# A change to a kernel

A Trainium2 kernel in raw Bass. Each change is traced through the code before it is run; then its result is given, and at the end why.

## The inputs

From the reference program:

~~~python
kernel_name = 'mk_vit_tower_d1_tok_img1024_r4_2f1231'
~~~

The reference program's inputs, by name, type and shape:

~~~text
x: float32 [16, 3, 96, 96]
L0_tok_W: float32 [256, 768]
L0_tok_b: float32 [256]
L0_tok_cls_token: float32 [1, 1, 256]
L0_tok_pos_embedding: float32 [1, 37, 256]
L0_attn_Wq: float32 [256, 1024]
L0_attn_Wk: float32 [256, 512]
L0_attn_Wv: float32 [256, 512]
L0_attn_Wo: float32 [1024, 256]
L0_ffn_shared_up: float32 [2, 128, 256]
L0_ffn_shared_down: float32 [2, 256, 128]
L0_ffn_routed_up: float32 [16, 128, 256]
L0_ffn_routed_down: float32 [16, 256, 128]
L0_ffn_router_w: float32 [16, 256]
~~~

## The kernel

This version passes the check below. Parts that the changes do not touch are left out, as marked.

~~~python
from contextlib import ExitStack
import concourse.bass as bass
from concourse import mybir
F32 = mybir.dt.float32
F32R = mybir.dt.float32r
BF16 = mybir.dt.bfloat16
ALU = mybir.AluOpType
ACT = mybir.ActivationFunctionType
AX_X = mybir.AxisListType.X
P = 128
IMAGES, PATCHES, TOKENS = 16, 36, 37
HALVES = 2
HT = IMAGES // HALVES * TOKENS
T = IMAGES * TOKENS
GROUPS = (3, 3, 2)
NG = HALVES * len(GROUPS)
GN = [g * TOKENS for g in GROUPS] * HALVES
G0 = [sum(GN[:g]) for g in range(NG)]
GMAX = max(GN)
TILES = -(-T // P)
TN = [min(P, T - i * P) for i in range(TILES)]
HID = 256
KH = HID // P
KP = 3 * 16 * 16 // P
D = 128
NH, NKV = 8, 4
ROPED = NH + NKV
QUAD = 4
# ... lines 29 to 35 stand in the diff
PADS = 4
MASKED = -1.0e30
EPS = 1e-5
QKV = (NH + 2 * NKV) * D
CHUNK = 512
SCALE = float(D) ** -0.5
def build(nc, xT, wpT, aux_w, aux_sel, w_qkv, w_o, w_ffn, w_r, cos_t, sin_t, ident_in, mask_in, gate_rows, out):
    outer = ExitStack()
    with outer:
        def sb(name, shape, dt=F32, scope=outer):
            return scope.enter_context(nc.sbuf_tensor(name, shape, dt))
        def sem(name):
            return outer.enter_context(nc.semaphore(name))
        aux_sb = sb("aux_sb", [P, HID])
        aux_parts = sb("aux_parts", [P, HID], F32R)
        aux_high = sb("aux_high", [P, HID], F32R)
        auxs_sb = sb("auxs_sb", [P, TOKENS])
        aux_pick = sb("aux_pick", [P, T], F32R)
        ident = sb("ident", [P, P])
        zeros = sb("zeros", [P, CHUNK], BF16)
# ... lines 56 to 60 left out
        wo_hi = sb("wo_hi", [P, NH, HID], F32R)
        wo_lo = sb("wo_lo", [P, NH, HID], F32R)
        wr_sb = sb("wr_sb", [P, KH, NROUTED])
        h = sb("h", [P, TILES, HID])
        hn = sb("hn", [P, 2, HID])
        hnT = sb("hnT", [P, KH, T])
        hnT_hi = sb("hnT_hi", [P, KH, T], F32R)
        hnT_lo = sb("hnT_lo", [P, KH, T], F32R)
        v_sb = sb("v_sb", [P, NG, NKV * D])
        stats = sb("stats", [P, 2 * TILES, 6])
        mv = sb("mv", [P, 2 * TILES, 2])
# ... lines 72 to 78 stand in the diff
        ssum = sb("ssum", [GMAX, NG, NH])
        sinv = sb("sinv", [GMAX, NG, NH])
        rmax = sb("rmax", [P, TILES])
        rsum = sb("rsum", [P, TILES])
        rinv = sb("rinv", [P, TILES])
        rlog = sb("rlog", [P, TILES, NROUTED])
# ... lines 85 to 88 left out
        gateT = sb("gateT", [NROUTED, T])
        early = ExitStack()
        x_sb = sb("x_sb", [P, KP, T], F32, early)
        wp_sb = sb("wp_sb", [P, KP, HID], F32, early)
        early.close()
        spread = ExitStack()
        gates = sb("gates", [P, NROUTED, T], F32, spread)
        spread.close()
        late = ExitStack()
        heads_hi = sb("heads_hi", [P, NH, T], F32R, late)
        heads_lo = sb("heads_lo", [P, NH, T], F32R, late)
        att = ExitStack()
# ... lines 101 to 112 stand in the diff
        wo_sb = sb("wo_sb", [P, NH, HID], F32, unsplit)
        unsplit.close()
        probs = sb("probs", [GMAX, 2, NH, GMAX], F32, att)
        probsT = sb("probsT", [GMAX, 2, NH, GMAX], F32, att)
        att.close()
        ffn = ExitStack()
# ... lines 119 to 124 left out
        yT = sb("yT", [P, KH, T], F32, ffn)
        ffn.close()
        late.close()
        bank = [outer.enter_context(nc.psum_tensor(f"bank{n}", [P, CHUNK], F32)) for n in range(8)]
        l_x = [sem(f"l_x{k}") for k in range(3)]
        l_later_x = [sem(f"l_later_x{n}") for n in range(3)]
        l_wp = [sem(f"l_wp{k}") for k in range(3)]
        l_aux = sem("l_aux")
        l_const = sem("l_const")
        l_qkv = [sem(f"l_qkv{c}") for c in range(QKV // CHUNK)]
        l_rope = sem("l_rope")
        l_wo = sem("l_wo")
# ... lines 137 to 141 left out
        c_pick = sem("c_pick")
        c_aux_high = sem("c_aux_high")
        c_aux = sem("c_aux")
        c_made = sem("c_made")
        qkv_hi_made = sem("qkv_hi_made")
        qkv_lo_made = sem("qkv_lo_made")
# ... lines 148 to 157 stand in the diff
        mv_made = sem("mv_made")
# ... lines 159 to 165 stand in the diff
        hnT_turned = sem("hnT_turned")
        hnT_kept = sem("hnT_kept")
        hi_made = sem("hi_made")
        lo_made = sem("lo_made")
        qk_made = sem("qk_made")
        qk_swapped = sem("qk_swapped")
# ... lines 172 to 174 left out
        v_made = sem("v_made")
# ... lines 176 to 214 left out
        y1_kept = sem("y1_kept")
        y_turned = sem("y_turned")
        out_made = sem("out_made")
        EXPERT_LOADS = [(a, a + 3) for a in range(0, NEXP, 3)]
        CHUNK_LOADS = [(0, 1), (1, 3), (3, KP)]
        GATE_LOADS = [(0, 1), (1, 2), (2, 4), (4, 10), (10, NROUTED)]
# ... lines 221 to 228 stand in the diff
            return 4 + n % 4 if n < ROPED else 4 + n % 2
        def rope_before(n):
            if n < ROPED:
                return n - 4 if n >= 4 else None
            return max(m for m in range(n) if rope_bank(m) == rope_bank(n))
        def tile(i):
            return slice(i * P, i * P + TN[i])
        def group(g):
            return slice(G0[g], G0[g] + GN[g])
        def half(b):
            return slice(b * HT, (b + 1) * HT)
        def tiles_with(t):
            return -(-t // P)
        def groups_with(t):
            return sum(G0[g] < t for g in range(NG))
        def quad(buf, g, c):
            return buf[0:GN[g], g % 2, QUAD * c:QUAD * c + QUAD, 0:GN[g]]
        def quad_bank(n, g, rows=None):
            return bank[n][0:rows or GN[g], 0:QUAD * GN[g]].rearrange("p (h t) -> p h t", h=QUAD)
        def per_head(buf, g, c):
            return buf[0:GN[g], g, QUAD * c:QUAD * c + QUAD].unsqueeze(2).broadcast_to([GN[g], QUAD, GN[g]])
        UNITS = [(e, b) for b in range(HALVES) for e in range(NSHARED)]
        UNITS += [(e, b) for e in range(NSHARED, NEXP) for b in range(HALVES)]
        NU = len(UNITS)
        def up_bank(u):
            return u % 2 if u < NSHARED * HALVES else u % 4
        def gated_before(u):
            return max(0, u - NSHARED * HALVES)
        def units_until(e):
            return max(u for u, (x, _) in enumerate(UNITS) if x == e) + 1
        def turned_bank(n):
            return bank[(2 if n < TILES else 4) + n % TILES % 2]
        def y_bank(b, m):
            return bank[(6, 4)[b] + m]
        block = outer.enter_context(nc.Block())
        @block.sync
        def _(sp):
            def load_projection(c):
                cs = slice(c * CHUNK, (c + 1) * CHUNK)
                sp.dma_start(wqkv_sb[:, :, cs], w_qkv[:, c, :, :]).then_inc(l_qkv[c], 16)
            for k, (c, d) in enumerate(CHUNK_LOADS):
                sp.dma_start(wp_sb[:, c:d, :], wpT[:, c:d, :]).then_inc(l_wp[k], 16)
            sp.dma_start(auxs_sb[:], aux_sel).then_inc(l_aux, 16)
            for n, (a, z) in enumerate(((P, 2 * P), (2 * P, 3 * P), (3 * P, T))):
                sp.dma_start(x_sb[:, :, a:z], xT[:, :, a:z]).then_inc(l_later_x[n], 16)
            sp.dma_start(ident[:], ident_in).then_inc(l_const, 16)
            load_projection(QKV_ORDER[0])
            sp.dma_start(mask_f[:], mask_in).then_inc(l_const, 16)
            load_projection(QKV_ORDER[1])
            sp.dma_start(cos_sb[:], cos_t).then_inc(l_rope, 16)
            sp.dma_start(sin_sb[:], sin_t).then_inc(l_rope, 16)
            for c in QKV_ORDER[2:]:
                load_projection(c)
            sp.dma_start(wo_sb[:], w_o).then_inc(l_wo, 16)
            sp.dma_start(wr_sb[:], w_r).then_inc(l_wr, 16)
            sp.wait_ge(qk_made, HALVES * ROPED)
            sp.wait_ge(v_made, NG)
# ... lines 286 to 290 left out
            for n, (a, z) in enumerate(GATE_LOADS):
                sp.dma_start(gates[:, a:z, :], gate_rows[a:z, :].unsqueeze(0).broadcast_to([P, z - a, T])).then_inc(l_gates[n], 16)
            for a, z in OUT_STORES:
                sp.wait_ge(out_made, z)
                rows = TN[z - 1]
                sp.dma_start(out[a * P:(z - 1) * P + rows, :].rearrange("(i p) c -> p i c", p=rows),
                             h[0:rows, a:z, :]).then_inc(s_out, 16)
# ... lines 298 to 317 stand in the diff
                pool.wait_ge(qk_swapped, n + 1)
                nc.gpsimd.tensor_tensor(swapped[:, n % 3, :], swapped[:, n % 3, :], sin_sb[:],
                                        ALU.mult).then_inc(qk_sin, 1)
            def normalise(g, c):
                pool.wait_ge(sc_exp, 2 * g + c + 1)
                pool.wait_ge(sc_inv, 2 * g + c + 1)
                nc.gpsimd.tensor_tensor(quad(probs, g, c), quad(probs, g, c), per_head(sinv, g, c),
                                        ALU.mult).then_inc(sc_norm, 1)
            def low_parts(e):
                pool.wait_ge(l_ffn[e // 3], 16)
                pool.wait_ge(exp_hi_made, e + 1)
                if e == 2:
                    pool.wait_ge(sc_made, 2 * NG)
# ... lines 331 to 343 stand in the diff
            normalise(0, 1)
            normalise(1, 0)
            for n in range(17, 20):
                sine(n)
            normalise(1, 1)
            sine(20)
            normalise(2, 0)
            sine(21)
            normalise(2, 1)
            sine(22)
            sine(23)
# ... lines 355 to 365 left out
        def _(act_e):
            for k, (c, d) in enumerate(CHUNK_LOADS):
                act_e.dma_start(x_sb[:, c:d, 0:P], xT[:, c:d, 0:P]).then_inc(l_x[k], 16)
            act_e.dma_start(aux_sb[:], aux_w).then_inc(l_aux, 16)
            def qkv_high(n):
                c = QKV_ORDER[n]
# ... lines 372 to 397 stand in the diff
                    act_e.wait_ge(qk_roped, n - 2)
                ps = bank[rope_bank(n)]
                nc.scalar.activation(swapped[0:64, n % 3, :], ps[64:128, 0:HT], ACT.Copy)
                nc.scalar.activation(swapped[64:128, n % 3, :], ps[0:64, 0:HT], ACT.Copy).then_inc(qk_swapped, 1)
            def keep_v(g):
                act_e.wait_ge(v_made, g + 1)
                nc.scalar.activation(v_sb[0:GN[g], g, :], bank[g % 2][0:GN[g], :], ACT.Copy).then_inc(v_kept, 1)
            def exps(g, c):
                act_e.wait_ge(sc_less, 2 * g + c + 1)
                nc.scalar.activation(quad(probs, g, c), quad(probs, g, c), ACT.Exp, scale=SCALE).then_inc(sc_exp, 1)
            def keep_pT(g, c):
                act_e.wait_ge(pT_turned, 2 * g + c + 1)
                if g >= 2:
                    act_e.wait_ge(pv_made, 2 * (g - 2) + c + 1)
                nc.scalar.activation(quad(probsT, g, c), quad_bank(6 + c, g), ACT.Copy).then_inc(pT_kept, 1)
            def heads_high(g, c):
                act_e.wait_ge(pv_made, 2 * g + c + 1)
                nc.scalar.activation(heads_hi[:, QUAD * c:QUAD * c + QUAD, group(g)], quad_bank(c, g, P),
                                     ACT.Copy).then_inc(pv_hi_kept, 1)
            def gelu(u):
                act_e.wait_ge(up_made, u + 1)
                if u >= ACT_RING:
                    act_e.wait_ge(act_lo_made, u - ACT_RING + 1)
                nc.scalar.activation(act[:, u % ACT_RING, :], bank[up_bank(u)][:, 0:HT], ACT.Gelu).then_inc(act_made, 1)
            def act_high(u):
                r = u % ACT_RING
                if u < NSHARED * HALVES:
                    act_e.wait_ge(act_made, u + 1)
                else:
                    act_e.wait_ge(act_gated, gated_before(u) + 1)
                if u >= ACT_RING:
                    act_e.wait_ge(y_made, u - ACT_RING + 1)
                nc.scalar.activation(act_hi[:, r, :], act[:, r, :], ACT.Copy).then_inc(act_hi_made, 1)
            def router_exp():
# ... lines 432 to 465 stand in the diff
            exps(0, 0)
            for n in range(11, 14):
                swap(n)
            keep_v(3)
            swap(14)
            exps(0, 1)
            keep_v(4)
            swap(15)
            swap(16)
            exps(1, 0)
            swap(17)
            keep_v(5)
            swap(18)
            exps(1, 1)
            swap(19)
            exps(2, 0)
            keep_pT(0, 0)
            swap(20)
# ... lines 484 to 487 left out
            swap(21)
            heads_high(0, 1)
            swap(22)
            keep_pT(1, 1)
            heads_high(1, 0)
            swap(23)
# ... lines 494 to 501 left out
            keep_pT(3, 1)
            heads_high(2, 1)
            exps(4, 1)
            heads_high(3, 0)
            inv_std(5)
            keep_pT(4, 0)
# ... lines 508 to 529 stand in the diff
            router_exp()
            act_high(1)
            gelu(2)
            act_high(2)
            gelu(3)
            gelu(4)
# ... lines 536 to 550 left out
            for u in range(12, NU):
                gelu(u)
                act_high(u - 1)
            act_high(NU - 1)
            for b in range(HALVES):
                act_e.wait_ge(y_made, NU - 1 + b)
# ... lines 557 to 614 stand in the diff
            def rope_add(n):
                b, head = rope_unit(n)
                dve.wait_ge(qk_cos, n + 1)
                dve.wait_ge(qk_sin, n + 1)
                nc.vector.tensor_tensor(qk[:, head, half(b)], qk[:, head, half(b)], swapped[:, n % 3, :],
                                        ALU.add).then_inc(qk_roped, 1)
# ... lines 621 to 626 left out
            def less_max(g, c):
                if g == 0 and c == 0:
                    dve.wait_ge(wo_lo_made, 1)
# ... lines 630 to 635 left out
                nc.vector.tensor_tensor(quad(probs, g, c), quad_bank(2 + c, g), per_head(smax, g, c),
                                        ALU.subtract).then_inc(sc_less, 1)
            def inv_sum(g, c):
                dve.wait_ge(sc_exp, 2 * g + c + 1)
                nc.vector.tensor_reduce(ssum[0:GN[g], g, QUAD * c:QUAD * c + QUAD], quad(probs, g, c),
                                        AX_X, ALU.add).then_inc(sc_sum, 1)
# ... lines 642 to 644 left out
            def heads_low(g, c):
                dve.wait_ge(pv_hi_kept, 2 * g + c + 1)
                hs = slice(QUAD * c, QUAD * c + QUAD)
                nc.vector.tensor_tensor(heads_lo[:, hs, group(g)], quad_bank(c, g, P),
                                        heads_hi[:, hs, group(g)].bitcast(F32), ALU.subtract).then_inc(pv_lo_kept, 1)
            def add_residual(i):
                dve.wait_ge(wo_made, i + 1)
                r = slice(0, TN[i])
                nc.vector.tensor_tensor(h[r, i, :], turned_bank(TILES + i)[r, 0:HID], h[r, i, :],
                                        ALU.add).then_inc(h_added, 1)
# ... lines 655 to 660 left out
            def router_less_max():
                logits = bank[2][0:P, 0:TILES * NROUTED].rearrange("p (i r) -> p i r", i=TILES)
# ... lines 663 to 666 left out
                nc.vector.tensor_tensor(rlog[:], logits, rmax[:].unsqueeze(2).broadcast_to(per_expert),
                                        ALU.subtract).then_inc(r_less, 1)
            def top_gates():
# ... lines 670 to 673 left out
                nc.vector.tensor_reduce(rsum[:], rexp[:, :, 0:NROUTED], AX_X, ALU.add).then_inc(r_sum, 1)
# ... lines 675 to 682 left out
                nc.vector.tensor_tensor(rlog[:], rexp[:, :, 0:NROUTED], rrest[:, :, 0:NROUTED],
                                        ALU.subtract).then_inc(r_kept, 1)
                dve.wait_ge(r_kept, 1)
                dve.wait_ge(r_inv, 1)
                nc.vector.tensor_tensor(gate[:], rlog[:], rinv[:].unsqueeze(2).broadcast_to(per_expert),
                                        ALU.mult).then_inc(r_gate, 1)
            def keep_gates():
                for n, (a, z) in enumerate(((0, CHUNK), (CHUNK, T))):
                    dve.wait_ge(g_turned, TILES)
                    nc.vector.tensor_copy(gateT[:, a:z], bank[3 - n][0:NROUTED, 0:z - a]).then_inc(g_kept, 1)
            def gated(u):
# ... lines 694 to 697 left out
                nc.vector.tensor_tensor(act[:, u % ACT_RING, :], act[:, u % ACT_RING, :],
                                        gates[:, e - NSHARED, half(b)], ALU.mult).then_inc(act_gated, 1)
            def act_low(u):
                r = u % ACT_RING
                dve.wait_ge(act_hi_made, u + 1)
                nc.vector.tensor_tensor(act_lo[:, r, :], act[:, r, :], act_hi[:, r, :].bitcast(F32),
                                        ALU.subtract).then_inc(act_lo_made, 1)
            def make_zeros():
                nc.vector.memset(zeros[:], 0.0).then_inc(zeros_made, 1)
            def split_added():
                dve.wait_ge(l_aux, 32)
                nc.vector.tensor_copy(aux_high[64:128, :], aux_sb[64:128, :]).then_inc(c_aux_high, 1)
                nc.vector.tensor_copy(aux_pick[:].rearrange("p (i t) -> p i t", t=TOKENS),
                                      auxs_sb[:].unsqueeze(1).broadcast_to([P, IMAGES, TOKENS])).then_inc(c_pick, 1)
                nc.vector.tensor_copy(aux_parts[0:64, :], aux_sb[0:64, :]).then_inc(c_aux, 1)
                dve.wait_ge(c_aux_high, 1)
                nc.vector.tensor_tensor(aux_parts[64:128, :], aux_sb[64:128, :], aux_high[64:128, :].bitcast(F32),
                                        ALU.subtract).then_inc(c_aux, 1)
            def constants(n):
                if n == 0:
                    dve.wait_ge(l_const, 32)
# ... lines 719 to 751 stand in the diff
            cosine(3)
            rope_add(2)
            cosine(4)
            rope_add(3)
# ... lines 756 to 768 stand in the diff
            less_max(0, 0)
            rope_add(8)
            rope_add(9)
            inv_sum(0, 0)
            cosine(11)
# ... lines 774 to 829 left out
            norm_apply(5)
            heads_low(3, 1)
            add_residual(1)
            less_max(5, 1)
            norm_stats(6)
            inv_sum(5, 1)
            zero_logits()
# ... lines 837 to 860 stand in the diff
            high_parts(3)
            act_low(1)
            act_low(2)
            keep_gates()
            act_low(3)
# ... lines 866 to 883 left out
            for u in range(12, NU):
                gated(u)
                act_low(u - 1)
                if u % HALVES == 1 and u // HALVES + 2 < NEXP:
                    high_parts(u // HALVES + 2)
            act_low(NU - 1)
            for b in range(HALVES):
                dve.wait_ge(y_made, NU - 1 + b)
                nc.vector.tensor_copy(yT[:, 1, half(b)], y_bank(b, 1)[:, 0:HT]).then_inc(y1_kept, 1)
            for i in range(TILES):
                dve.wait_ge(y_turned, i + 1)
                r = slice(0, TN[i])
                nc.vector.tensor_tensor(h[r, i, :], bank[i % 4][r, 0:HID], h[r, i, :],
                                        ALU.add).then_inc(out_made, 1)
        @block.tensor
        def _(pe):
            def three(ps, pairs, more=False):
                for n, (a_hi, a_lo, b_hi, b_lo) in enumerate(pairs):
                    for m, (a, b) in enumerate(((a_hi, b_hi), (a_hi, b_lo), (a_lo, b_hi))):
                        last = nc.tensor.matmul(ps, a, b, start=(n == 0 and m == 0),
                                                stop=(n == len(pairs) - 1 and m == 2 and not more))
                return last
            def warm_up():
                pe.wait_ge(zeros_made, 1)
# ... lines 908 to 923 stand in the diff
                            pe.wait_ge(l_wp[n], 16)
                            pe.wait_ge(l_x[n], 16)
                    nc.tensor.matmul(ps, x_sb[:, k, tile(i)], wp_sb[:, k, :], start=(k == 0), stop=False)
            def tokens_added(i):
# ... lines 928 to 934 stand in the diff
                if n == 0:
# ... lines 936 to 942 stand in the diff
                last.then_inc(hnT_turned, 1)
            def project(n):
                b, head = rope_unit(n)
                if n % ROPED == 0:
                    pe.wait_ge(lo_made, tiles_with((b + 1) * HT))
                if n < ROPED:
                    pe.wait_ge(qkv_lo_made, QKV_ORDER.index(head * D // CHUNK) + 1)
# ... lines 950 to 955 stand in the diff
                       for k in range(KH)]).then_inc(qk_made, 1)
            def values(g):
                pe.wait_ge(lo_made, tiles_with(G0[g] + GN[g]))
                if g == 0:
                    pe.wait_ge(qkv_lo_made, 4)
                if g >= 2:
                    pe.wait_ge(v_kept, g - 1)
                else:
                    pe.wait_ge(h_kept, TILES)
                vs = slice(ROPED * D, QKV)
                three(bank[g % 2][0:GN[g], :],
                      [(hnT_hi[:, k, group(g)], hnT_lo[:, k, group(g)], wqkv_hi[:, k, vs], wqkv_lo[:, k, vs])
                       for k in range(KH)]).then_inc(v_made, 1)
            def scores(g, c):
# ... lines 970 to 976 stand in the diff
                                 mask_b[0:GN[g], :, 0:GN[g]], start=True, stop=False, skip_group_check=True)
                for j in range(QUAD):
                    hd = QUAD * c + j
                    last = nc.tensor.matmul(bank[2 + c][0:GN[g], j * GN[g]:(j + 1) * GN[g]],
                                            qk[:, hd, group(g)], qk[:, NH + hd * NKV // NH, group(g)],
                                            start=False, stop=(j == QUAD - 1), skip_group_check=True)
                last.then_inc(sc_made, 1)
            def turn_probs(g, c):
# ... lines 985 to 987 left out
                else:
                    pe.wait_ge(qk_cos, ROPED)
                for j in range(QUAD):
                    last = nc.tensor.transpose(bank[6 + c][0:GN[g], j * GN[g]:(j + 1) * GN[g]],
# ... lines 992 to 994 left out
            def attend(g, c):
# ... lines 996 to 998 left out
                else:
                    pe.wait_ge(v_kept, NG)
                for j in range(2):
                    kv = 2 * c + j
                    last = nc.tensor.matmul(
                        bank[c][:, 2 * j * GN[g]:2 * (j + 1) * GN[g]].rearrange("p (h t) -> p h t", h=2),
                        v_sb[0:GN[g], g, kv * D:(kv + 1) * D],
                        probsT[0:GN[g], g % 2, 2 * kv:2 * kv + 2, 0:GN[g]], start=True, stop=True)
                last.then_inc(pv_made, 1)
            def project_out(i):
                pe.wait_ge(pv_lo_kept, 2 * groups_with(i * P + TN[i]))
                if i == 0:
# ... lines 1011 to 1017 stand in the diff
            def route(i):
# ... lines 1019 to 1025 stand in the diff
                last.then_inc(rl_made, 1)
            def turn_gates():
                pe.wait_ge(r_gate, 1)
                for i in range(TILES):
                    turned, at = (bank[3], i * P) if i * P < CHUNK else (bank[2], 0)
                    nc.tensor.transpose(turned[0:NROUTED, at:at + TN[i]], gate[0:TN[i], i, :],
                                        ident[0:TN[i], 0:TN[i]]).then_inc(g_turned, 1)
            def up(u):
# ... lines 1034 to 1036 left out
                pe.wait_ge(lo_made, TILES + tiles_with((b + 1) * HT))
                if u < 2:
                    pe.wait_ge(pv_lo_kept, 2 * NG)
                elif up_bank(u) < 2 or u >= 8:
# ... lines 1041 to 1043 left out
                three(bank[up_bank(u)][:, 0:HT],
                      [(exp_hi[:, s, k * P:(k + 1) * P], exp_lo[:, s, k * P:(k + 1) * P],
                        hnT_hi[:, k, half(b)], hnT_lo[:, k, half(b)]) for k in range(KH)]).then_inc(up_made, 1)
            def down(u):
                e, b = UNITS[u]
                s, r = e % SPLIT_RING, u % ACT_RING
                if e == 0:
# ... lines 1051 to 1057 stand in the diff
                    for n, (w, a) in enumerate(((exp_hi, act_hi), (exp_hi, act_lo), (exp_lo, act_hi))):
                        last = nc.tensor.matmul(y_bank(b, m)[:, 0:HT], w[:, s, ws], a[:, r, :],
                                                start=(e == 0 and n == 0), stop=(e == NEXP - 1 and n == 2))
                last.then_inc(y_made, 1)
            def turn_back(i):
                pe.wait_ge(y0_kept, 1 + (i * P + TN[i] > HT))
                pe.wait_ge(y1_kept, 1 + (i * P + TN[i] > HT))
# ... lines 1065 to 1068 left out
                for m in range(KH):
                    last = nc.tensor.transpose(bank[i % 4][0:TN[i], m * P:(m + 1) * P], yT[:, m, tile(i)], ident[:])
                last.then_inc(y_turned, 1)
            warm_up()
            tokens(0)
            tokens_added(0)
            tokens(1)
# ... lines 1076 to 1101 stand in the diff
            values(3)
            for n in range(11, 14):
                project(n)
            values(4)
            scores(0, 1)
            project(14)
            scores(1, 0)
            project(15)
            project(16)
            values(5)
            project(17)
# ... lines 1113 to 1115 left out
            project(18)
            project(19)
            turn_probs(0, 1)
            scores(2, 1)
            project(20)
            attend(0, 0)
            turn_probs(1, 0)
            project(21)
            turn_probs(1, 1)
            attend(0, 1)
            project(22)
            attend(1, 0)
            project(23)
# ... lines 1129 to 1148 left out
            turn_norm(5)
# ... lines 1150 to 1153 left out
            turn_norm(6)
# ... lines 1155 to 1157 left out
            turn_norm(7)
# ... lines 1159 to 1161 left out
            turn_norm(8)
# ... lines 1163 to 1165 left out
            turn_norm(9)
# ... lines 1167 to 1187 left out
def kernel(x, L0_tok_W, L0_tok_b, L0_tok_cls_token, L0_tok_pos_embedding, L0_attn_Wq, L0_attn_Wk, L0_attn_Wv,
# ... lines 1189 to 1195 left out
    px = px.reshape(KP, P, IMAGES, PATCHES)
    xT = np.zeros((KP, P, IMAGES, TOKENS), px.dtype)
    xT[:, :, :, 1:] = px
    xT = xT.reshape(KP, P, T).transpose(1, 0, 2)
    wpT = np.asarray(L0_tok_W).reshape(HID, KP, P).transpose(2, 1, 0)
    added = np.concatenate([np.asarray(L0_tok_pos_embedding)[0], np.asarray(L0_tok_b)[None],
                            np.asarray(L0_tok_cls_token)[0]])
    one = np.zeros((TOKENS + 2, TOKENS), np.float32)
    one[:TOKENS] = np.eye(TOKENS)
    one[TOKENS, 1:] = 1
    one[TOKENS + 1, 0] = 1
    aux_w = np.zeros((2, P // 2, HID), added.dtype)
    aux_w[:, :TOKENS + 2] = added
    aux_w = aux_w.reshape(P, HID)
    aux_sel = np.zeros((2, P // 2, TOKENS), np.float32)
    aux_sel[:, :TOKENS + 2] = one
    aux_sel = aux_sel.reshape(P, TOKENS)
    w_qkv = np.concatenate([np.asarray(L0_attn_Wq), np.asarray(L0_attn_Wk), np.asarray(L0_attn_Wv)], axis=1)
    w_qkv = w_qkv.reshape(KH, P, QKV // CHUNK, CHUNK).transpose(1, 2, 0, 3)
    w_o = np.asarray(L0_attn_Wo).reshape(NH, P, HID).transpose(1, 0, 2)
    ups = np.concatenate([np.asarray(L0_ffn_shared_up), np.asarray(L0_ffn_routed_up)])
    downs = np.concatenate([np.asarray(L0_ffn_shared_down), np.asarray(L0_ffn_routed_down)])
    ups = ups.reshape(NEXP, P, KH, P).transpose(3, 0, 2, 1).reshape(P, NEXP, KH * P)
    w_ffn = np.concatenate([ups, downs.transpose(2, 0, 1)], axis=2)
    w_r = np.asarray(L0_ffn_router_w).reshape(NROUTED, KH, P).transpose(2, 1, 0)
    inv_freq = (1.0 / 10000.0 ** (np.arange(0, D, 2, dtype=np.float32) / np.float32(D))).astype(np.float32)
    freqs = np.outer(np.arange(TOKENS, dtype=np.float32), inv_freq)
    emb = np.concatenate([freqs, freqs], axis=1).T
    sign = np.where(np.arange(D) < D // 2, -1.0, 1.0)[:, None]
    cos_t = np.tile(np.cos(emb), (1, IMAGES // HALVES))
    sin_t = np.tile(np.sin(emb) * sign, (1, IMAGES // HALVES))
# ... lines 1227 to 1238 left out
    gate_rows = nc.dram_tensor("gate_rows", (NROUTED, T), F32, kind="Internal").ap()
    out = nc.dram_tensor("out", (T, HID), F32, kind="ExternalOutput").ap()
    build(nc, *args, gate_rows, out)
    got = run_bass_kernel_spmd(nc, [arrays], core_ids=[0]).results[0]["out"]
    return got.reshape(IMAGES, TOKENS, HID)
~~~

## The check

Each version is built for the chip and then run in the instruction-level simulator with its race detector on. The run must end, and the outputs must be finite and agree with the reference within bounds. A version can fail by a data race, a semaphore race, a deadlock, NaN or inf, wrong values, a read of memory that it has not written, or a refusal by the build. The simulator fills memory that was never written with NaN and refuses most reads of bytes that still belong to an earlier tile. The race detector takes semaphore waits and drains, with what follows from them, as order. Queue order serves between TensorE's matmuls and transposes, except in the row-tile case below; on another engine it does not order a compute instruction's write after an earlier compute instruction's read, whatever the distance. It also counts as data races, when nothing orders them, two engines on one PSUM bank and 32-partition quadrant, reads included; two matmuls from different row tiles of one tiling mode into one bank and quadrant; and two Pool instructions in which different Q7 cores both read or both write the same 16 partitions, the cores being counted from each operand's start partition. A wait on an engine's compute instruction covers its earlier compute instructions. Most reads of SBUF or PSUM bytes last written under another tensor's name are refused, padding included.

## Change 1, to the kernel above

~~~diff
--- before.py
+++ after.py
@@ -29,7 +29,6 @@
 NSHARED, NROUTED, TOPK = 2, 16, 4
 NEXP = NSHARED + NROUTED
 EXPW = KH * P + HID
-SPLIT_FROM = 2
 SPLIT_RING = 4
 WARM_UPS = 7
 ACT_RING = 4
@@ -72,7 +71,6 @@
         vare = sb("vare", [P, 2 * TILES])
         lnv = sb("lnv", [P, 2 * TILES])
         y0 = sb("y0", [P, 2 * TILES])
-        y0y0 = sb("y0y0", [P, 2 * TILES])
         vyy = sb("vyy", [P, 2 * TILES])
         rstd = sb("rstd", [P, 2 * TILES])
         smax = sb("smax", [GMAX, NG, NH])
@@ -101,12 +99,6 @@
         wqkv_sb = sb("wqkv_sb", [P, KH, QKV], F32, att)
         wqkv_hi = sb("wqkv_hi", [P, KH, QKV], F32R, att)
         wqkv_lo = sb("wqkv_lo", [P, KH, QKV], F32R, att)
-        parts = ExitStack()
-        wp_hi = sb("wp_hi", [P, KP, HID], F32R, parts)
-        wp_lo = sb("wp_lo", [P, KP, HID], F32R, parts)
-        x_hi = sb("x_hi", [P, KP, T - SPLIT_FROM * P], F32R, parts)
-        x_lo = sb("x_lo", [P, KP, T - SPLIT_FROM * P], F32R, parts)
-        parts.close()
         qk = sb("qk", [P, ROPED, T], F32, att)
         swapped = sb("swapped", [P, 3, HT], F32, att)
         unsplit = ExitStack()
@@ -148,10 +140,6 @@
         wo_hi_made = sem("wo_hi_made")
         wo_lo_made = sem("wo_lo_made")
         zeros_made = sem("zeros_made")
-        wp_hi_made = sem("wp_hi_made")
-        wp_lo_made = sem("wp_lo_made")
-        x_hi_made = sem("x_hi_made")
-        x_lo_made = sem("x_lo_made")
         tok_made = sem("tok_made")
         h_kept = sem("h_kept")
         stats_made = sem("stats_made")
@@ -159,7 +147,6 @@
         vare_made = sem("vare_made")
         ln_made = sem("ln_made")
         y0_made = sem("y0_made")
-        yy_made = sem("yy_made")
         vyy_made = sem("vyy_made")
         rstd_made = sem("rstd_made")
         hn_made = sem("hn_made")
@@ -221,8 +208,8 @@
         OUT_STORES = [(0, 2), (2, 4), (4, TILES)]
         QKV_ORDER = (0, 2, 1, 3)
         ROPE_ORDER = [0, 8, 1, 2, 9, 3, 4, 10, 5, 6, 11, 7]
-        def split_tile(i):
-            return slice((i - SPLIT_FROM) * P, (i - SPLIT_FROM) * P + TN[i])
+        def token_bank(i):
+            return bank[(0, 1, 6, 7, 0)[i]]
         def rope_unit(n):
             return n // ROPED, ROPE_ORDER[n % ROPED]
         def rope_bank(n):
@@ -298,20 +285,6 @@
             sp.wait_ge(s_out, 16 * len(OUT_STORES))
         @block.gpsimd
         def _(pool):
-            def wp_low():
-                pool.wait_ge(wp_hi_made, 1)
-                nc.gpsimd.tensor_tensor(wp_lo[:], wp_sb[:], wp_hi[:].bitcast(F32), ALU.subtract).then_inc(wp_lo_made, 1)
-            def qkv_low(n):
-                c = QKV_ORDER[n]
-                cs = slice(c * CHUNK, (c + 1) * CHUNK)
-                pool.wait_ge(l_qkv[c], 16)
-                pool.wait_ge(qkv_hi_made, n + 1)
-                nc.gpsimd.tensor_tensor(wqkv_lo[:, :, cs], wqkv_sb[:, :, cs], wqkv_hi[:, :, cs].bitcast(F32),
-                                        ALU.subtract).then_inc(qkv_lo_made, 1)
-            def wo_low():
-                pool.wait_ge(l_wo, 16)
-                pool.wait_ge(wo_hi_made, 1)
-                nc.gpsimd.tensor_tensor(wo_lo[:], wo_sb[:], wo_hi[:].bitcast(F32), ALU.subtract).then_inc(wo_lo_made, 1)
             def sine(n):
                 if n == 0:
                     pool.wait_ge(l_rope, 32)
@@ -331,13 +304,7 @@
                 nc.gpsimd.tensor_tensor(exp_lo[:, e % SPLIT_RING, :], ffn_sb[:, e, :],
                                         exp_hi[:, e % SPLIT_RING, :].bitcast(F32),
                                         ALU.subtract).then_inc(exp_lo_made, 1)
-            wp_low()
-            for n in range(0, 4):
-                qkv_low(n)
-            for n in range(0, 8):
-                sine(n)
-            wo_low()
-            for n in range(8, 16):
+            for n in range(0, 16):
                 sine(n)
             normalise(0, 0)
             sine(16)
@@ -372,26 +339,31 @@
                 cs = slice(c * CHUNK, (c + 1) * CHUNK)
                 act_e.wait_ge(l_qkv[c], 16)
                 nc.scalar.activation(wqkv_hi[:, :, cs], wqkv_sb[:, :, cs], ACT.Copy).then_inc(qkv_hi_made, 1)
-            def patches_high(i):
-                if i < TILES - 1:
-                    act_e.wait_ge(l_later_x[i - 1], 16)
-                nc.scalar.activation(x_hi[:, :, split_tile(i)], x_sb[:, :, tile(i)], ACT.Copy).then_inc(x_hi_made, 1)
             def keep_tokens(i):
-                act_e.wait_ge(tok_made, i + 1)
-                nc.scalar.activation(h[0:TN[i], i, :], bank[i % 2][0:TN[i], 0:HID], ACT.Copy).then_inc(h_kept, 1)
+                act_e.wait_ge(hn_made, i + 1)
+                nc.scalar.activation(h[0:TN[i], i, :], token_bank(i)[0:TN[i], 0:HID], ACT.Copy).then_inc(h_kept, 1)
             def inv_std(n):
                 r = slice(0, TN[n % TILES])
                 act_e.wait_ge(vare_made, n + 1)
-                nc.scalar.activation(lnv[r, n:n + 1], vare[r, n:n + 1], ACT.Ln).then_inc(ln_made, 1)
+                nc.scalar.activation(lnv[r, n:n + 1], vare[r, n:n + 1], ACT.Ln, scale=-2.0).then_inc(ln_made, 1)
                 act_e.wait_ge(ln_made, n + 1)
                 nc.scalar.activation(y0[r, n:n + 1], lnv[r, n:n + 1], ACT.Exp, scale=-0.5).then_inc(y0_made, 1)
-            def keep_turned(n):
+            def turned_high(n):
                 i = n % TILES
                 act_e.wait_ge(hnT_turned, n + 1)
                 if n >= TILES:
-                    act_e.wait_ge(lo_made, i + 1)
+                    act_e.wait_ge(qk_made, HALVES * ROPED)
+                    act_e.wait_ge(v_made, NG)
+                src = turned_bank(n)[:, 0:KH * TN[i]].rearrange("p (k t) -> p k t", k=KH)
+                nc.scalar.activation(hnT_hi[:, :, tile(i)], src, ACT.Copy).then_inc(hi_made, 1)
+            def keep_turned(n):
+                i = n % TILES
+                act_e.wait_ge(lo_made, n + 1)
                 src = turned_bank(n)[:, 0:KH * TN[i]].rearrange("p (k t) -> p k t", k=KH)
                 nc.scalar.activation(hnT[:, :, tile(i)], src, ACT.Copy).then_inc(hnT_kept, 1)
+            def wo_high():
+                act_e.wait_ge(l_wo, 16)
+                nc.scalar.activation(wo_hi[:], wo_sb[:], ACT.Copy).then_inc(wo_hi_made, 1)
             def swap(n):
                 act_e.wait_ge(qk_made, n + 1)
                 if n >= 3:
@@ -432,34 +404,33 @@
                 act_e.wait_ge(r_less, 1)
                 nc.scalar.activation(rexp[:, :, 0:NROUTED], rlog[:], ACT.Exp).then_inc(r_exp, 1)
             act_e.preload_act_table_set("natural_log_exp_and_others")
+            inv_std(0)
             keep_tokens(0)
-            patches_high(2)
-            inv_std(0)
-            patches_high(3)
+            qkv_high(0)
+            inv_std(1)
+            turned_high(0)
             keep_tokens(1)
-            patches_high(4)
-            qkv_high(0)
-            keep_tokens(2)
-            inv_std(1)
             qkv_high(1)
             inv_std(2)
-            keep_turned(0)
+            turned_high(1)
+            keep_tokens(2)
+            turned_high(2)
+            qkv_high(2)
+            inv_std(3)
             keep_tokens(3)
-            keep_turned(1)
-            qkv_high(2)
-            keep_turned(2)
+            turned_high(3)
             qkv_high(3)
-            inv_std(3)
+            inv_std(4)
             keep_tokens(4)
             swap(0)
-            swap(1)
-            inv_std(4)
-            keep_turned(3)
-            for n in range(2, 8):
+            turned_high(4)
+            for n in range(1, 4):
+                swap(n)
+            wo_high()
+            for n in range(4, 8):
                 swap(n)
             keep_v(0)
             keep_v(1)
-            keep_turned(4)
             keep_v(2)
             for n in range(8, 11):
                 swap(n)
@@ -508,22 +479,27 @@
             exps(5, 0)
             heads_high(3, 1)
             keep_pT(4, 1)
-            keep_turned(5)
+            turned_high(5)
             heads_high(4, 0)
             exps(5, 1)
             inv_std(6)
             keep_pT(5, 0)
             heads_high(4, 1)
+            keep_turned(5)
             keep_pT(5, 1)
-            keep_turned(6)
+            turned_high(6)
             heads_high(5, 0)
             heads_high(5, 1)
             inv_std(7)
+            keep_turned(6)
+            turned_high(7)
+            inv_std(8)
             keep_turned(7)
-            inv_std(8)
-            keep_turned(8)
+            turned_high(8)
             inv_std(9)
             gelu(0)
+            keep_turned(8)
+            turned_high(9)
             keep_turned(9)
             act_high(0)
             gelu(1)
@@ -557,58 +533,53 @@
                 nc.scalar.activation(yT[:, 0, half(b)], y_bank(b, 0)[:, 0:HT], ACT.Copy).then_inc(y0_kept, 1)
         @block.vector
         def _(dve):
-            def wp_high():
-                for n in range(len(CHUNK_LOADS)):
-                    dve.wait_ge(l_wp[n], 16)
-                nc.vector.tensor_copy(wp_hi[:], wp_sb[:]).then_inc(wp_hi_made, 1)
-            def patches_low(i):
-                dve.wait_ge(x_hi_made, i - SPLIT_FROM + 1)
-                nc.vector.tensor_tensor(x_lo[:, :, split_tile(i)], x_sb[:, :, tile(i)],
-                                        x_hi[:, :, split_tile(i)].bitcast(F32), ALU.subtract).then_inc(x_lo_made, 1)
+            def qkv_low(n):
+                c = QKV_ORDER[n]
+                cs = slice(c * CHUNK, (c + 1) * CHUNK)
+                dve.wait_ge(qkv_hi_made, n + 1)
+                nc.vector.tensor_tensor(wqkv_lo[:, :, cs], wqkv_sb[:, :, cs], wqkv_hi[:, :, cs].bitcast(F32),
+                                        ALU.subtract).then_inc(qkv_lo_made, 1)
+            def normed(n):
+                i = n % TILES
+                return token_bank(i)[0:TN[i], 0:HID] if n < TILES else h[0:TN[i], i, :]
             def norm_stats(n):
                 i = n % TILES
                 r = slice(0, TN[i])
                 if n < TILES:
-                    dve.wait_ge(h_kept, n + 1)
+                    dve.wait_ge(tok_made, n + 1)
                 else:
                     dve.wait_ge(h_added, i + 1)
-                nc.vector.bn_stats(stats[r, n, :], h[r, i, :]).then_inc(stats_made, 1)
+                nc.vector.bn_stats(stats[r, n, :], normed(n)).then_inc(stats_made, 1)
                 dve.wait_ge(stats_made, n + 1)
                 nc.vector.bn_aggr(mv[r, n, :], stats[r, n, :]).then_inc(mv_made, 1)
                 dve.wait_ge(mv_made, n + 1)
-                nc.vector.tensor_scalar(vare[r, n:n + 1], mv[r, n, 1:2], EPS, None, ALU.add).then_inc(vare_made, 1)
+                nc.vector.tensor_scalar(vare[r, n:n + 1], mv[r, n, 1:2], EPS, -0.5, ALU.add,
+                                        ALU.mult).then_inc(vare_made, 1)
             def norm_apply(n):
                 i = n % TILES
                 r = slice(0, TN[i])
+                one = slice(n, n + 1)
                 dve.wait_ge(y0_made, n + 1)
-                nc.vector.tensor_tensor(y0y0[r, n:n + 1], y0[r, n:n + 1], y0[r, n:n + 1],
-                                        ALU.mult).then_inc(yy_made, 1)
-                dve.wait_ge(yy_made, n + 1)
-                nc.vector.tensor_scalar(vyy[r, n:n + 1], y0y0[r, n:n + 1], vare[r, n:n + 1], -0.5,
+                nc.vector.tensor_scalar(vyy[r, one], y0[r, one], y0[r, one], vare[r, one],
                                         ALU.mult, ALU.mult).then_inc(vyy_made, 1)
                 dve.wait_ge(vyy_made, n + 1)
-                nc.vector.scalar_tensor_tensor(out=rstd[r, n:n + 1], in0=vyy[r, n:n + 1], scalar=1.5,
-                                               in1=y0[r, n:n + 1], op0=ALU.add, op1=ALU.mult).then_inc(rstd_made, 1)
+                nc.vector.tensor_scalar(rstd[r, one], vyy[r, one], 1.5, y0[r, one],
+                                        ALU.add, ALU.mult).then_inc(rstd_made, 1)
                 dve.wait_ge(rstd_made, n + 1)
                 if n >= 2:
                     dve.wait_ge(hnT_turned, n - 1)
-                nc.vector.tensor_scalar(hn[r, n % 2, :], h[r, i, :], mv[r, n, 0:1], rstd[r, n:n + 1],
+                nc.vector.tensor_scalar(hn[r, n % 2, :], normed(n), mv[r, n, 0:1], rstd[r, one],
                                         ALU.subtract, ALU.mult).then_inc(hn_made, 1)
-            def split(n):
+            def turned_low(n):
                 i = n % TILES
-                dve.wait_ge(hnT_kept, n + 1)
-                if n >= TILES:
-                    dve.wait_ge(qk_made, HALVES * ROPED)
-                    dve.wait_ge(v_made, NG)
-                nc.vector.tensor_copy(hnT_hi[:, :, tile(i)], hnT[:, :, tile(i)]).then_inc(hi_made, 1)
                 dve.wait_ge(hi_made, n + 1)
-                nc.vector.tensor_tensor(hnT_lo[:, :, tile(i)], hnT[:, :, tile(i)],
-                                        hnT_hi[:, :, tile(i)].bitcast(F32), ALU.subtract).then_inc(lo_made, 1)
+                src = turned_bank(n)[:, 0:KH * TN[i]].rearrange("p (k t) -> p k t", k=KH)
+                nc.vector.tensor_tensor(hnT_lo[:, :, tile(i)], src, hnT_hi[:, :, tile(i)].bitcast(F32),
+                                        ALU.subtract).then_inc(lo_made, 1)
             def cosine(n):
                 b, head = rope_unit(n)
                 if n == 0:
                     dve.wait_ge(l_rope, 32)
-                    dve.wait_ge(tok_made, TILES)
                 dve.wait_ge(qk_swapped, n + 1)
                 nc.vector.tensor_tensor(qk[:, head, half(b)], bank[rope_bank(n)][:, 0:HT], cos_sb[:],
                                         ALU.mult).then_inc(qk_cos, 1)
@@ -719,33 +690,36 @@
                     nc.vector.tensor_copy(ident_b[:], ident[:]).then_inc(c_made, 1)
                 else:
                     nc.vector.tensor_copy(mask_b[:], mask_f[:].unsqueeze(1).broadcast_to([GMAX, QUAD, GMAX])).then_inc(c_made, 1)
-            def wo_high():
-                dve.wait_ge(l_wo, 16)
-                nc.vector.tensor_copy(wo_hi[:], wo_sb[:]).then_inc(wo_hi_made, 1)
+            def wo_low():
+                dve.wait_ge(wo_hi_made, 1)
+                nc.vector.tensor_tensor(wo_lo[:], wo_sb[:], wo_hi[:].bitcast(F32), ALU.subtract).then_inc(wo_lo_made, 1)
             def zero_logits():
                 dve.wait_ge(sc_less, 2 * NG)
                 nc.vector.memset(bank[2][0:P, 0:TILES * NROUTED], 0.0).then_inc(rl_zeroed, 1)
             make_zeros()
-            wp_high()
             split_added()
             norm_stats(0)
-            patches_low(2)
             norm_apply(0)
-            patches_low(3)
+            constants(0)
             norm_stats(1)
-            patches_low(4)
+            norm_apply(1)
+            qkv_low(0)
             norm_stats(2)
-            norm_apply(1)
+            turned_low(0)
             norm_apply(2)
-            for n in range(0, 3):
-                split(n)
+            qkv_low(1)
             norm_stats(3)
+            turned_low(1)
+            turned_low(2)
             norm_apply(3)
+            qkv_low(2)
             norm_stats(4)
+            norm_apply(4)
+            turned_low(3)
             cosine(0)
+            qkv_low(3)
+            turned_low(4)
             cosine(1)
-            wo_high()
-            constants(0)
             rope_add(0)
             cosine(2)
             rope_add(1)
@@ -756,13 +730,11 @@
             rope_add(4)
             cosine(5)
             rope_add(5)
-            norm_apply(4)
+            wo_low()
             cosine(6)
             rope_add(6)
             cosine(7)
             constants(1)
-            split(3)
-            split(4)
             rope_add(7)
             for n in range(8, 11):
                 cosine(n)
@@ -837,24 +809,24 @@
             norm_apply(6)
             heads_low(4, 0)
             heads_low(4, 1)
+            turned_low(5)
             add_residual(2)
             high_parts(1)
             norm_stats(7)
-            split(5)
             norm_apply(7)
             heads_low(5, 0)
             heads_low(5, 1)
+            turned_low(6)
             add_residual(3)
-            split(6)
             norm_stats(8)
-            split(7)
+            turned_low(7)
             norm_apply(8)
             add_residual(4)
             norm_stats(9)
             high_parts(2)
             norm_apply(9)
-            split(8)
-            split(9)
+            turned_low(8)
+            turned_low(9)
             router_less_max()
             act_low(0)
             top_gates()
@@ -908,16 +880,11 @@
                 for _ in range(WARM_UPS):
                     nc.tensor.matmul(bank[7][:], zeros[:, 0:P], zeros[:], start=True, stop=True)
             def tokens(i):
-                ps = bank[i % 2][0:TN[i], 0:HID]
-                if i >= SPLIT_FROM:
-                    pe.wait_ge(wp_lo_made, 1)
-                    pe.wait_ge(x_lo_made, i - SPLIT_FROM + 1)
-                    pe.wait_ge(h_kept, i - 1)
-                    three(ps, [(x_hi[:, k, split_tile(i)], x_lo[:, k, split_tile(i)], wp_hi[:, k, :], wp_lo[:, k, :])
-                               for k in range(KP)], more=True)
-                    return
-                if i == 1:
-                    pe.wait_ge(l_later_x[0], 16)
+                ps = token_bank(i)[0:TN[i], 0:HID]
+                if 0 < i < TILES - 1:
+                    pe.wait_ge(l_later_x[i - 1], 16)
+                if i == TILES - 1:
+                    pe.wait_ge(h_kept, 1)
                 for k in range(KP):
                     for n, (first, _) in enumerate(CHUNK_LOADS):
                         if k == first and i == 0:
@@ -928,7 +895,7 @@
                 if i == 0:
                     pe.wait_ge(c_pick, 1)
                     pe.wait_ge(c_aux, 2)
-                nc.tensor.matmul(bank[i % 2][0:TN[i], 0:HID], aux_pick[:, tile(i)], aux_parts[:], start=False,
+                nc.tensor.matmul(token_bank(i)[0:TN[i], 0:HID], aux_pick[:, tile(i)], aux_parts[:], start=False,
                                  stop=True).then_inc(tok_made, 1)
             def turn_norm(n):
                 i = n % TILES
@@ -936,7 +903,7 @@
                     pe.wait_ge(l_const, 32)
                 pe.wait_ge(hn_made, n + 1)
                 if 2 <= n < TILES:
-                    pe.wait_ge(hnT_kept, n - 1)
+                    pe.wait_ge(lo_made, n - 1)
                 for k in range(KH):
                     last = nc.tensor.transpose(turned_bank(n)[:, k * TN[i]:(k + 1) * TN[i]],
                                                hn[0:TN[i], n % 2, k * P:(k + 1) * P], ident[0:TN[i], 0:TN[i]])
@@ -950,6 +917,8 @@
                 before = rope_before(n)
                 if before is not None:
                     pe.wait_ge(qk_cos, before + 1)
+                elif n >= 2:
+                    pe.wait_ge(h_kept, n + 1)
                 cs = slice(head * D, (head + 1) * D)
                 three(bank[rope_bank(n)][:, 0:HT],
                       [(wqkv_hi[:, k, cs], wqkv_lo[:, k, cs], hnT_hi[:, k, half(b)], hnT_lo[:, k, half(b)])
@@ -970,7 +939,7 @@
                 pe.wait_ge(qk_roped, ROPED * (g // len(GROUPS)) + (c + 1) * ROPED // 2)
                 if g == 0:
                     pe.wait_ge(c_made, 2)
-                    pe.wait_ge(hnT_kept, TILES)
+                    pe.wait_ge(lo_made, TILES)
                 if g:
                     pe.wait_ge(sc_less, 2 * (g - 1) + c + 1)
                 nc.tensor.matmul(quad_bank(2 + c, g), ident_b[0:GN[g], 0:GN[g]],
@@ -1011,7 +980,7 @@
                     pe.wait_ge(wo_lo_made, 1)
                     pe.wait_ge(qk_cos, HALVES * ROPED)
                 if i >= 2:
-                    pe.wait_ge(hnT_kept, TILES + i - 1)
+                    pe.wait_ge(hnT_kept, i - 1)
                 three(turned_bank(TILES + i)[0:TN[i], 0:HID],
                       [(heads_hi[:, k, tile(i)], heads_lo[:, k, tile(i)], wo_hi[:, k, :], wo_lo[:, k, :])
                        for k in range(NH)]).then_inc(wo_made, 1)
@@ -1019,7 +988,7 @@
                 if i == 0:
                     pe.wait_ge(l_wr, 16)
                     pe.wait_ge(rl_zeroed, 1)
-                pe.wait_ge(hnT_kept, TILES + i + 1)
+                pe.wait_ge(hnT_kept, i + 1)
                 for k in range(KH):
                     last = nc.tensor.matmul(bank[2][0:TN[i], i * NROUTED:(i + 1) * NROUTED], hnT[:, k, tile(i)],
                                             wr_sb[:, k, :], start=(k == 0), stop=(k == KH - 1))
@@ -1051,7 +1020,7 @@
                     if b == 0:
                         pe.wait_ge(pT_kept, 2 * NG)
                     else:
-                        pe.wait_ge(hnT_kept, 2 * TILES)
+                        pe.wait_ge(hnT_kept, TILES)
                 pe.wait_ge(act_lo_made, u + 1)
                 for m in range(KH):
                     ws = slice(KH * P + m * P, KH * P + (m + 1) * P)
@@ -1076,26 +1045,26 @@
             tokens_added(1)
             tokens(2)
             tokens_added(2)
+            turn_norm(0)
             tokens(3)
-            turn_norm(0)
             tokens_added(3)
             turn_norm(1)
             turn_norm(2)
             tokens(4)
+            tokens_added(4)
             project(0)
-            tokens_added(4)
-            for n in range(1, 4):
+            turn_norm(3)
+            project(1)
+            project(2)
+            turn_norm(4)
+            for n in range(3, 6):
                 project(n)
-            turn_norm(3)
-            project(4)
-            project(5)
             values(0)
             project(6)
             project(7)
             values(1)
             project(8)
             values(2)
-            turn_norm(4)
             project(9)
             project(10)
             scores(0, 0)
~~~

### Trace

1. Diff, in order.
   - SPLIT_FROM, `y0y0`, `yy_made`, the `parts` scope (`wp_hi/lo`, `x_hi/lo`) and their four semaphores go.
   - `token_bank(i)` gives banks 0, 1, 6, 7, 0.
   - Pool loses `wp_low`, `qkv_low` and `wo_low`; its sines run 0 to 15.
   - ACT: `keep_tokens` waits `hn_made` and reads `token_bank`; `inv_std` uses Ln with scale -2; `turned_high` is new; `keep_turned` waits `lo_made`, only for n = 5 to 9; `wo_high` arrives; the order changes.
   - DVE: `qkv_low`, `wo_low`, `normed` and `turned_low` are new; the norm arithmetic changes; `cosine(0)` drops `tok_made`; the order changes.
   - PE: `tokens` is plain fp32; waits on `hnT_kept` become `lo_made` or are renumbered; `project` gains an `h_kept` wait; the order changes.

2. Memory. Does dropping `parts` or the `tok_made` wait expose an alias? `early` holds x_sb (14208 bytes) and wp_sb (6144), 20352 in all. `late` opens with heads_hi and heads_lo, 18944 each, 37888 in all, so `att` starts beyond x_sb. `qk` formerly overlaid `parts`, which explains the old wait in `cosine(0)`. With `parts` gone nothing of tokens lies under `qk`. Heads writes over x_sb follow `pv_made`, after the token matmuls. Space shrinks.

3. Norm arithmetic. `vare` is now -0.5(var+eps); Ln with `scale=-2.0` gives ln(var+eps), positive argument. y0 = exp(-0.5 ln). `vyy` = y0·y0·vare = -0.5·v·y0². `rstd` = (vyy+1.5)·y0, the same Newton step. Both pointer scalars are fp32 `[r,1]`, one dtype as the Trainium skill's VectorE page requires. vyy waits `y0_made`, which follows `vare_made` through ACT; `rstd` waits `vyy_made`. Sound.

4. Token inputs. `tokens(1..3)` wait `l_later_x[0..2]`; tile 4 is columns 512 to 591, within the last load (384 to T), already waited for by PE at tile 3. Tile 0 waits per chunk. Writes with `start=(k == 0)` into distinct banks; the aux matmul closes each group.

5. Token banks. Can PE, DVE and ACT meet in one? DVE stats and apply read after `tok_made`; `keep_tokens(i)` waits `hn_made` i+1, so ACT follows DVE. `tokens(4)` reuses bank 0 after `h_kept` 1. project(2) uses bank 6 and waits `h_kept` 3; project(3), bank 7, waits 4. project(0) and (1) use banks 4 and 5, untouched. Warm-up in bank 7 precedes tokens(3) on PE. values(0), (1) wait `h_kept` 5. No conflict.

6. First-pass turned banks: n = 0..4 give 2, 3, 2, 3, 2. `turned_high` waits `hnT_turned`; `turned_low` waits `hi_made`; turn_norm(2), (3), (4) wait `lo_made` 1, 2, 3, exactly the previous tenant. scores(0) waits `lo_made` 5 before banks 2 and 3. `turned_low` has one PSUM input and one SBUF input, legal. `hn` slots: apply(n) waits `hnT_turned` n-1.

7. Does the first pass deadlock?
   - DVE stats0, apply0, stats1 need only tokens, inv0 and DMAs. apply1 needs inv1, behind keep0 and qkv_high0: free.
   - turned_low0 needs turn_norm(0), after tokens_added(2): free. apply2 needs inv2, behind turned_high0, keep1, qkv_high1: free.
   - turned_low1 and 2 need turn_norm(1), (2); the latter needs `lo_made` 1, already given. apply3 needs inv3, behind turned_high2 and qkv_high2.
   - stats4 needs tokens(4), which needs `h_kept` 1. apply4 needs inv4, behind keep3 and turned_high3; that needs turn_norm(3), behind project(0), which needs `lo_made` 3 and `qkv_lo_made` 1: both met.
   - cosine0 needs swap0, behind keep4 (hn 5). turned_low4 needs turn_norm(4), behind project(2) (`h_kept` 3) and turned_high4, behind swap0. Met. project(4) waits `qk_cos` 1, and project(7), head 10, waits `qkv_lo_made` 2.
   The chain runs through.

8. Weight splits. `qkv_low` drops `l_qkv` but waits `qkv_hi_made`, whose ACT producer waited for that load, and both go in QKV_ORDER. `wo_low` likewise. `less_max(0, 0)` still waits `wo_lo_made` before probs overlays wo_sb, and that increment follows `wo_high`'s read. ACT reaches `wo_high` after swap(3); DVE reaches wo_low after rope_add(5), which needs swap(5), behind wo_high, which waits for a DMA only.

9. Second pass. Is overwriting hnT_hi ordered after its readers? `turned_high` waits `qk_made` 24 and `v_made` 6; `turned_low` inherits that through `hi_made`. Banks are 4, 5, 4, 5, 4. project_out(2) waits `hnT_kept` 1, keep_turned(5), which follows turned_low(5) by `lo_made` 6. route(i) waits `hnT_kept` i+1; `down` for b=1 waits 5. The renumbering fits, as keep_turned now runs only five times and hnT has no first-pass reader shown.

10. Second-pass ordering. keep_turned(5) sits behind heads_high(4,1) and keep_pT(5,0); keep6 behind inv7, which needs add_residual(2); keep7 behind inv8, which needs add_residual(3); keep8 behind gelu(0), which needs up(0).
    - project_out(2), (3), (4) need keep5, keep6, keep7, each set by earlier residuals, so no printed cycle appears.
    - turned_low(7) needs turned_high(7), behind inv7 and keep6; up(0) needs `lo_made` 8, which is turned_low(7), given before gelu(0).
    - turned_low(9) needs turned_high(9), behind gelu(0) and keep8 (`lo_made` 9); turned_low(8) precedes it.
    The PE call order around project_out, route and up(0) is left out. A route(3) issued before up(0), or project_out(2) before attend(4,1), would close a cycle, but the printed lines do not show that.

11. Residual reads. `add_residual` reads ACT-written h after `wo_made`; PE had waited `h_kept` 5 at values(0), so the order carries. The removed Pool work leaves `sine` and `normalise` with their own waits.

12. Weighing. The riskiest new access is keeping tokens in PSUM while three engines share banks 0, 1, 6, 7; `act_e.wait_ge(hn_made, i + 1)`, project's `pe.wait_ge(h_kept, n + 1)` and the other waits of step 5 close it. The remaining doubt is a stall in the unprinted PE order. The forecast is a pass.

Verdict before the run: it passes the check (chance of passing: 83 in 100).

### Result

The version passed the check.

## Why change 1 passed

A near version deadlocked:

~~~text
DeadlockException: Deadlock detected!
simulate(): machine quiescent with 50 timeline(s) still parked — deadlock:
  core 0 I-1099: parked on SemWait { wait: SyncWait { sync_type: semaphore, id: 164, ant_name: Some("sc_exp"), wait_mode: sem_ge_imm, wait_value: Some(12), wait_reg: None }, receive_overhead_ns: 7 }
  core 0 I-177: parked on SemWait { wait: SyncWait { sync_type: semaphore, id: 164, ant_name: Some("sc_exp"), wait_mode: sem_ge_imm, wait_value: Some(12), wait_reg: None }, receive_overhead_ns: 8 }
[cut]
~~~

From that version to this one:

~~~diff
--- before.py
+++ after.py
@@ -481,5 +481,4 @@
             keep_pT(4, 1)
             turned_high(5)
-            keep_turned(5)
             heads_high(4, 0)
             exps(5, 1)
@@ -487,17 +486,18 @@
             keep_pT(5, 0)
             heads_high(4, 1)
+            keep_turned(5)
             keep_pT(5, 1)
             turned_high(6)
-            keep_turned(6)
             heads_high(5, 0)
             heads_high(5, 1)
             inv_std(7)
+            keep_turned(6)
             turned_high(7)
+            inv_std(8)
             keep_turned(7)
-            inv_std(8)
             turned_high(8)
-            keep_turned(8)
             inv_std(9)
             gelu(0)
+            keep_turned(8)
             turned_high(9)
             keep_turned(9)
@@ -810,13 +810,13 @@
             heads_low(4, 0)
             heads_low(4, 1)
+            turned_low(5)
             add_residual(2)
             high_parts(1)
             norm_stats(7)
-            turned_low(5)
             norm_apply(7)
             heads_low(5, 0)
             heads_low(5, 1)
+            turned_low(6)
             add_residual(3)
-            turned_low(6)
             norm_stats(8)
             turned_low(7)
~~~

The riskiest place is the in-order second-pass queues. ACT now runs `exps(5, 1)` and `heads_high(4, 1)` before `keep_turned(5)`; DVE runs `turned_low(5)` before `add_residual(2)`.

The near version had `keep_turned(5)` before `exps(5, 1)`. There `act_e.wait_ge(lo_made, n + 1)` needs 6, given by `turned_low(5)`. On DVE that stood behind `inv_sum(5, 1)`, whose `dve.wait_ge(sc_exp, 2 * g + c + 1)` needs 12, the increment of `exps(5, 1)`. The cycle is closed. The message shows two waits on `sc_exp` at 12: likely `inv_sum(5, 1)` and Pool's `normalise(5, 1)`, though it does not name them.

More cycles stood there, masked by the first (not run apart); some of them also run through `keep_turned(5)`. `heads_low(4, 0)` needed `heads_high(4, 0)`, behind `keep_turned(5)`. And `turned_low(5)` stood after `add_residual(2)`, which needs `project_out(2)`, whose `pe.wait_ge(hnT_kept, i - 1)` needs 1, from `keep_turned(5)`. The later ACT place and the earlier DVE place remove these two. Others ran through `keep_turned(6)`, which stood before `heads_high(5, 0)` while `turned_low(6)` stood after `heads_low(5, 0)`, and through `keep_turned(8)`, which stood before `inv_std(9)` while `turned_low(8)` stands after `norm_apply(9)`; their moves remove those.

The rule comes from the code: a wait whose increment stands behind it, across engines that each issue in order, never ends.

On a chip. No chip run of this version is shown, and a pass in the simulator leaves that open.

The trace in hindsight. Step 10 decided it, but partly: it placed keep5 behind `heads_high(4,1)` and followed the residuals, yet never traced `lo_made` 6 back through DVE past `inv_sum(5, 1)` to `exps(5, 1)`, the cycle that the near version met. It rested on the left-out PE order for `route` and `project_out`; the pass settles that doubt.

Step 4 is false in "into distinct banks": five tiles use four banks, tiles 0 and 4 both bank 0; step 5 gives that reuse and its wait on `h_kept` 1. The other counts recomputed hold, among them 20352 and 37888 bytes, `lo_made` 1, 2, 3 and second-pass banks 4, 5, 4, 5, 4.

To carry over. Where a change moves an evacuation earlier or later on one in-order engine, follow its wait to the producing call on the other engine, then check every wait ahead of that call for an increment that stands behind the moved one.
